# Wider moving operand for the attention value matmuls, with a padded value buffer and a new PSUM layout, and a reordering of score and transpose work in the TensorE attention loop

A Trainium2 kernel in raw Bass, reviewed for correctness before it was run.

## The reference

~~~python
import numpy as np
import jax
import jax.numpy as jnp
def _softmax(x, axis=-1):
    return jax.nn.softmax(x, axis=axis)
def _gelu(x):
    return jax.nn.gelu(x, approximate=True)
def _silu(x):
    return jax.nn.silu(x)
def _sigmoid(x):
    return jax.nn.sigmoid(x)
def _layernorm(x, axis=-1, eps=1e-05):
    m = jnp.mean(x, axis=axis, keepdims=True)
    v = jnp.var(x, axis=axis, keepdims=True)
    return (x - m) / jnp.sqrt(v + eps)
def _scatter_add(tgt, idx, src, axis=0):
    return tgt.at[idx].add(src)
def _segment_sum(src, seg, n):
    return jax.ops.segment_sum(src, seg, n)
kernel_name = 'mk_xattn_ffn_d1_seqx_r8_200a4c'
def setup_inputs(seed: int=0):
    np.random.seed(seed)
    _w = jnp.asarray
    def _rec_inputs():
        import jax
        import jax.numpy as jnp
        _rk = jax.random.key(seed)
        x = -0.0002928 + 1 * jax.random.normal(jax.random.fold_in(_rk, 1), (4, 256, 128), jnp.float32)
        _lenS = 256 - jax.random.randint(jax.random.fold_in(_rk, 7), (4,), 0, max(1, 256 // 4) + 1, jnp.int32)
        _lenS2 = 256 - jax.random.randint(jax.random.fold_in(_rk, 8), (4,), 0, max(1, 256 // 4) + 1, jnp.int32)
        _ctx_1024P = jax.random.normal(jax.random.fold_in(_rk, 11), (4, 16, 128), jnp.float32)
        _ctx_1024c = jax.random.dirichlet(jax.random.fold_in(_rk, 511), 0.3 * jnp.ones((16,), jnp.float32), (4, 256))
        _ctx_1024t = jnp.einsum('bsk,bkd->bsd', _ctx_1024c, _ctx_1024P)
        _ctx_1024t = _ctx_1024t * jax.lax.rsqrt(jnp.mean(jnp.square(_ctx_1024t)) + 1e-12) * 0.953939
        ctx_1024 = -1.39393e-06 + 0.999914 * (_ctx_1024t + 0.3 * jax.random.normal(jax.random.fold_in(_rk, 611), (4, 256, 128), jnp.float32))
        return (x, ctx_1024)
    x, ctx_1024 = _rec_inputs()
    def _L0_xattn_setup():
        import jax, jax.numpy as jnp
        import numpy as np
        N_HEAD = 16
        MAX_SEQ_LEN = 256
        RATIO = 1
        NEG_INF = -jnp.inf
        def make_alibi_bias(n_head: int, max_seq_len: int, ratio: int) -> jnp.ndarray:
            s = jnp.arange(max_seq_len)[None, :] * ratio
            t = jnp.arange(max_seq_len * ratio)[:, None]
            bias = (s - t).astype(jnp.float32)
            bias = jnp.where(bias > 0, NEG_INF, bias)
            m = jnp.cumprod(jnp.full((n_head,), 2.0 ** (-8.0 / n_head), dtype=jnp.float32))
            return bias[None, :, :] * m[:, None, None]
        key = jax.random.key(seed)
        kq, kk, kv = jax.random.split(key, 3)
        B, T, D = (2, 256, 128)
        return {'q': jax.random.normal(kq, (B, T, D), dtype=jnp.float32), 'k': jax.random.normal(kk, (B, T, D), dtype=jnp.float32), 'v': jax.random.normal(kv, (B, T, D), dtype=jnp.float32)}
    _L0_xattn_all = _L0_xattn_setup()
    _L0_xattn_in = {k: v for k, v in _L0_xattn_all.items() if k in ()}
    del _L0_xattn_all
    def _L0_ffn_setup():
        import jax, jax.numpy as jnp
        import numpy as np
        HIDDEN = 128
        FFN = 512
        NUM_EXPERTS = 8
        TOP_K = 2
        BATCH, SEQ = (2, 256)
        key = jax.random.key(seed)
        ks = jax.random.split(key, 6)
        s_h = 1.0 / np.sqrt(HIDDEN)
        s_f = 1.0 / np.sqrt(FFN)
        return {'hidden_states': jax.random.normal(ks[0], (BATCH, SEQ, HIDDEN), jnp.float32), 'gate_w': jax.random.uniform(ks[1], (HIDDEN, NUM_EXPERTS), jnp.float32, -s_h, s_h), 'gate_b': jax.random.uniform(ks[2], (NUM_EXPERTS,), jnp.float32, -s_h, s_h), 'w1': jax.random.uniform(ks[3], (NUM_EXPERTS, HIDDEN, FFN), jnp.float32, -s_h, s_h), 'w3': jax.random.uniform(ks[4], (NUM_EXPERTS, HIDDEN, FFN), jnp.float32, -s_h, s_h), 'w2': jax.random.uniform(ks[5], (NUM_EXPERTS, FFN, HIDDEN), jnp.float32, -s_f, s_f)}
    _L0_ffn_all = _L0_ffn_setup()
    _L0_ffn_in = {k: v for k, v in _L0_ffn_all.items() if k in ('gate_w', 'gate_b', 'w1', 'w3', 'w2')}
    del _L0_ffn_all
    return {'x': x, 'ctx_1024': ctx_1024, 'L0_ffn_gate_w': _L0_ffn_in['gate_w'], 'L0_ffn_gate_b': _L0_ffn_in['gate_b'], 'L0_ffn_w1': _L0_ffn_in['w1'], 'L0_ffn_w3': _L0_ffn_in['w3'], 'L0_ffn_w2': _L0_ffn_in['w2']}
def reference(x, ctx_1024, L0_ffn_gate_w, L0_ffn_gate_b, L0_ffn_w1, L0_ffn_w3, L0_ffn_w2):
    import jax
    import jax.numpy as jnp
    def _L0_xattn_ref(q, k, v):
        import jax, jax.numpy as jnp
        import numpy as np
        N_HEAD = 16
        MAX_SEQ_LEN = 256
        RATIO = 1
        NEG_INF = -jnp.inf
        def make_alibi_bias(n_head: int, max_seq_len: int, ratio: int) -> jnp.ndarray:
            s = jnp.arange(max_seq_len)[None, :] * ratio
            t = jnp.arange(max_seq_len * ratio)[:, None]
            bias = (s - t).astype(jnp.float32)
            bias = jnp.where(bias > 0, NEG_INF, bias)
            m = jnp.cumprod(jnp.full((n_head,), 2.0 ** (-8.0 / n_head), dtype=jnp.float32))
            return bias[None, :, :] * m[:, None, None]
        B, T, D = q.shape
        S = k.shape[1]
        H = N_HEAD
        dh = D // H
        qh = q.reshape(B, T, H, dh).transpose(0, 2, 1, 3)
        kh = k.reshape(B, S, H, dh).transpose(0, 2, 1, 3)
        vh = v.reshape(B, S, H, dh).transpose(0, 2, 1, 3)
        scores = jnp.einsum('bhtd,bhsd->bhts', qh, kh) / jnp.sqrt(jnp.float32(dh))
        bias = make_alibi_bias(H, MAX_SEQ_LEN, RATIO)[:, -T:, -S:]
        attn = jax.nn.softmax(scores + bias[None], axis=-1)
        out = jnp.einsum('bhts,bhsd->bhtd', attn, vh)
        return out.transpose(0, 2, 1, 3).reshape(B, T, D)
    def _L0_ffn_ref(hidden_states, gate_w, gate_b, w1, w3, w2):
        import jax, jax.numpy as jnp
        import numpy as np
        HIDDEN = 128
        FFN = 512
        NUM_EXPERTS = 8
        TOP_K = 2
        BATCH, SEQ = (2, 256)
        B, S, D = hidden_states.shape
        T = B * S
        x = hidden_states.reshape(T, D)
        logits = x @ gate_w + gate_b
        probs = jax.nn.softmax(logits.astype(jnp.float32), axis=-1)
        top_w, top_idx = jax.lax.top_k(probs, TOP_K)
        top_w = top_w / jnp.sum(top_w, axis=-1, keepdims=True)
        combine = jnp.zeros((T, NUM_EXPERTS), jnp.float32)
        combine = combine.at[jnp.arange(T)[:, None], top_idx].set(top_w)
        combine = combine.astype(x.dtype)
        h = jax.nn.silu(jnp.einsum('td,edf->tef', x, w1)) * jnp.einsum('td,edf->tef', x, w3)
        out_e = jnp.einsum('tef,efd->ted', h, w2)
        out = jnp.einsum('ted,te->td', out_e, combine)
        return out.reshape(B, S, D)
    x = x + _L0_xattn_ref(_layernorm(x, axis=-1), ctx_1024, ctx_1024)
    x = x + _L0_ffn_ref(_layernorm(x, axis=-1), L0_ffn_gate_w, L0_ffn_gate_b, L0_ffn_w1, L0_ffn_w3, L0_ffn_w2)
    return x
_drawn_inputs = setup_inputs
def setup_inputs(seed=0):
    import zlib
    import numpy as np
    out = dict(_drawn_inputs(seed))
    spreads = {}
    factors = {'L0_ffn_gate_b': 4.325}
    for name, (base, spread) in spreads.items():
        noise = np.random.default_rng([zlib.crc32(name.encode()), seed]).standard_normal(out[name].shape)
        drawn = base * np.exp(spread * noise) if base else spread * noise
        out[name] = jnp.asarray(drawn.astype(out[name].dtype))
    for name, factor in factors.items():
        out[name] = (out[name] * factor).astype(out[name].dtype)
    return out
~~~

## The kernel before

This version passed the check below.

Parts that the change does not touch are left out, as marked.

~~~python
from contextlib import ExitStack
import numpy as np
import concourse.bass as bass
from concourse import mybir
P = 128
BATCH, SEQ, D = 4, 256, 128
HEADS, HEAD_DIM = 16, 8
EXPERTS, FFN, TOP_K = 8, 512, 2
EPS = 1e-5
TILES = BATCH * SEQ // P
TPB = SEQ // P
GROUPS = HEADS // 4
ROWS = 32
QK_COLS = 3 * HEAD_DIM
MAX_COL = QK_COLS + 4
VCOLS = HEAD_DIM + 1
HALF = HEADS // 2
SCORE_COLS = SEQ + P
FT = FFN // P
TOKENS = BATCH * SEQ
SLOTS = P
SLOT_TILES = TOP_K * TOKENS // SLOTS + EXPERTS - 1
SEEN = TOKENS - SEQ
EARLY = -(-(TOP_K * SEEN - EXPERTS * (SLOTS - 1)) // SLOTS)
LATER = SLOT_TILES - EARLY
PAD_TILES = SLOT_TILES - TOP_K * TOKENS // SLOTS
PADS = EXPERTS + PAD_TILES
SLOT_ROWS = EXPERTS * TOKENS + PAD_TILES * SLOTS
WEIGHT_COL, TARGET_COL = D, D + 1
TOKEN_COL = D + 2
ROW = D + 3
DIRECT = 2
STORED = SLOT_TILES - DIRECT
UP_BUFFERS = 6
UP_ROWS = D * 2 * FFN // SEQ
ROUNDS = tuple((TPB * b, TPB * (b + 1)) for b in range(BATCH))
NEVER = 3e38
def constants():
    def high(a):
        bits = np.ascontiguousarray(a, np.float32).view(np.uint32).astype(np.uint64)
        return ((bits + 0x800) & 0xFFFFF000).astype(np.uint32).view(np.float32)
    slope = np.cumprod(np.full(HEADS, 2.0 ** (-8.0 / HEADS), np.float32), dtype=np.float32)
    token = np.arange(SEQ, dtype=np.float32).reshape(TPB, P).T[:, :, None]
    q = np.zeros((P, TPB, HEADS, 8), np.float32)
    k = np.zeros((P, TPB, HEADS, 8), np.float32)
    down = (-token * slope).astype(np.float32)
    q[..., 0], q[..., 1] = high(slope), slope - high(slope)
# ... lines 48 to 70 left out
def build(nc, x, ctx_in, gate_w, gate_b, w2, up_w, consts, route, every_token, out, slots, results):
    F32, F32R, BF16 = mybir.dt.float32, mybir.dt.float32r, mybir.dt.bfloat16
    I32 = mybir.dt.int32
    ALU, ACT, AX = mybir.AluOpType, mybir.ActivationFunctionType, mybir.AxisListType
    ds = bass.ds
    with ExitStack() as stack:
        def sb(name, shape, dt=F32):
            return stack.enter_context(nc.sbuf_tensor(name, shape, dt))
        def sem(name):
            return stack.enter_context(nc.semaphore(name))
        n_const = TPB * HEADS * 8
        cf = sb("cf", [P, 3 * P + 2 * n_const])
        ident = cf[:, 0:P]
# ... lines 84 to 87 left out
        x_in = tokens[:, 0].rearrange("p (t d) -> p t d", d=D)
        x_norm = tokens[:, 1].rearrange("p (t d) -> p t d", d=D)
        q_nat = tokens[:, 2].rearrange("p (n r) -> p n r", r=ROWS)
        k_nat = tokens[:, 3].rearrange("p (n r) -> p n r", r=ROWS)
        k_in = sb("k_in", [P, TPB, D])
        gate_sb = sb("gate_sb", [P, EXPERTS])
        bias_sb = sb("bias_sb", [P, EXPERTS])
        w_down = sb("w_down", [P, EXPERTS * FFN])
        w_up = [sb(f"w_up{i}", [P, 2 * FFN]) for i in range(UP_BUFFERS)]
        n_shared = EXPERTS + 3 * EXPERTS * EXPERTS + LATER
        rc = sb("rc", [P, P + n_shared + TILES * TOP_K + PADS + TILES])
        token_no = sb("token_no", [P, TOKENS])
        bn = sb("bn", [P, TILES, 6])
        stats = sb("stats", [P, TILES * 2])
        veps = sb("veps", [P, TILES])
        power = sb("power", [P, TILES])
        rstd = sb("rstd", [P, TILES])
        qk_t = sb("qk_t", [P, GROUPS, 2, SEQ], F32R)
        q_max_t = sb("q_max_t", [P, GROUPS, SEQ], F32R)
        neg_max = sb("neg_max", [P, TPB, 4])
        max_nat = sb("max_nat", [P, TPB, 4, ROWS])
        nothing = sb("nothing", [P, 1])
        unused_silu = sb("unused_silu", [P, 1])
        zeros = sb("zeros", [P, TPB * D])
        v_nat = [sb(f"v_nat{i}", [P, TPB, HEADS, VCOLS]) for i in range(2)]
        probs = [[sb(f"probs{i}{h}", [P, 2, SCORE_COLS]) for h in range(2)] for i in range(2)]
        neg_mean = sb("neg_mean", [P, TILES])
        shift = sb("shift", [P, TILES])
        o_nat = [sb(f"o_nat{i}", [P, TPB, HALF, VCOLS]) for i in range(2)]
        r_den = sb("r_den", [P, TPB, HALF])
        attn = sb("attn", [P, TPB, HALF, HEAD_DIM])
        x_mid = sb("x_mid", [P, TILES, D])
        pads = sb("pads", [P, PADS, ROW])
        xm = sb("xm", [P, TILES, TOP_K, ROW])
        xt = sb("xt", [P, TOKENS])
        logits = sb("logits", [P, TILES, EXPERTS])
        top = sb("top", [P, TILES, 8])
        rest = sb("rest", [P, TILES, EXPERTS])
        before_b = sb("before_b", [P, P], BF16)
        ones_b = sb("ones_b", [P, P], BF16)
        chosen = sb("chosen", [P, TILES, EXPERTS], BF16)
        best = sb("best", [P, TILES, 8])
        others = sb("others", [P, TILES, EXPERTS])
        is_best = sb("is_best", [P, TILES, EXPERTS])
        ratio = sb("ratio", [P, TILES])
        bottom = sb("bottom", [P, TILES])
        limits = sb("limits", [P, 3])
        place = sb("place", [P, len(ROUNDS), TPB + 1, EXPERTS])
        own_place = sb("own_place", [P, TILES, EXPERTS])
# ... lines 137 to 161 left out
        banks = stack.enter_context(nc.psum_tensor("banks", [P, 8, 512], F32))
        s1 = banks[:, 0:2]
        s2 = [banks[:, 2:4], banks[:, 4:6]]
        pv = banks[:, 6]
        misc = banks[:, 7]
        g_ps = [banks[:, 0], banks[:, 1]]
        u_ps = [banks[:, 2], banks[:, 3]]
        y_ps = banks[:, 6, 0:D]
        xs_ps = banks[:, 5, 0:SLOTS]
        sums_ps = [banks[:, 4], banks[:, 7]]
        at = P
        first_slot = rc[:, at:at + EXPERTS]
        at += EXPERTS
        full, begun, up_to = (rc[:, at + i * EXPERTS * EXPERTS:at + (i + 1) * EXPERTS * EXPERTS]
                              .rearrange("p (e f) -> p e f", e=EXPERTS) for i in range(3))
        at += 3 * EXPERTS * EXPERTS
        tile_no = rc[:, at:at + LATER]
        at += LATER
        targets = rc[:, at:at + TILES * TOP_K].rearrange("p (t k) -> p t k", k=TOP_K)
        at += TILES * TOP_K
        unused = rc[:, at:at + PADS]
        own_token = rc[:, at + PADS:at + PADS + TILES]
        def round_logits(r):
            lo, hi = ROUNDS[r]
            return misc[:, SEQ:SEQ + (hi - lo) * EXPERTS].rearrange("p (t e) -> p t e", e=EXPERTS)
        def round_ranks(r):
            lo, hi = ROUNDS[r]
            bank = banks[:, 0] if r == BATCH - 2 else misc
            return bank[:, SEQ:SEQ + (hi - lo + 1) * EXPERTS]\
                .rearrange("p (t e) -> p t e", e=EXPERTS)
        k_rows = k_nat[:, :, 0:QK_COLS].rearrange("p n (r c) -> p n r c", c=HEAD_DIM)
        first_s1 = ((s1, banks[:, 5:7]), (banks[:, 2:4], s1), (banks[:, 5:7],))
        heads_out = pv[:, 0:TPB * HALF * VCOLS].rearrange("p (t h c) -> p t h c", t=TPB, c=VCOLS)
        def diagonal(bank):
            return bank.rearrange("p (a b) -> p a b", b=SEQ)[:, :, 0:P]
        const_in = sem("const_in")
        first_in = sem("first_in")
        k_loaded = sem("k_loaded")
        rest_in = sem("rest_in")
        gate_in = sem("gate_in")
        w_in = sem("w_in")
        route_in = sem("route_in")
        x1_ready = sem("x1_ready")
        q_high = sem("q_high")
        pads_zeroed = sem("pads_zeroed")
        pads_ready = sem("pads_ready")
        pads_in = sem("pads_in")
        slots_out = [sem(f"slots_out{i}") for i in range(2)]
        xs_in = [sem(f"xs_in{t}") for t in range(SLOT_TILES)]
        y_out = sem("y_out")
        tokens_in = sem("tokens_in")
        results_zeroed = sem("results_zeroed")
        y_in = [sem(f"y_in{i}") for i in range(TILES // TPB)]
        out_sem = sem("out_sem")
        dve_chain = sem("dve_chain")
        pool_chain = sem("pool_chain")
        masks_ready = sem("masks_ready")
# ... lines 219 to 223 left out
        stacked = sem("stacked")
        stack_kept = sem("stack_kept")
        s1_done = [sem(f"s1_done{i}") for i in range(2)]
        max_done = [sem(f"max_done{i}") for i in range(2)]
        max_split = sem("max_split")
        max_turned = sem("max_turned")
        q_max_ready = sem("q_max_ready")
        s2_done = [sem(f"s2_done{i}") for i in range(2)]
        exp_done = [sem(f"exp_done{i}") for i in range(2)]
        pv_done = [sem(f"pv_done{i}") for i in range(2)]
        pv_kept = sem("pv_kept")
# ... lines 235 to 262 left out
        sums_done = sem("sums_done")
        def after(n):
            return n + 1
        block = stack.enter_context(nc.Block())
        LAST = BATCH - 1
        @block.sync
        def _(sp):
# ... lines 270 to 328 left out
            sp.wait_ge(rows_ready, 2)
            sp.wait_ge(slots_out[1], 16 * TOP_K * SEQ // P)
            for t in range(EARLY, SLOT_TILES):
                load_slots([t])
# ... lines 333 to 343 left out
        def _(pe):
            for s in pv_done:
                pe.sem_inc(s, 1)
            def stack_group(g, bank):
                for nat, at in ((q_nat, 0), (k_nat, SEQ)):
                    for t in range(TPB):
                        src = nat[:, t * HEADS + 4 * g:t * HEADS + 4 * g + 4, :]
                        last = nc.tensor.transpose(bank[:, at + t * P:at + (t + 1) * P],
                                                   src.rearrange("p h r -> p (h r)"), ident)
                last.then_inc(stacked, 1)
            def masked(banks_, mask):
# ... lines 355 to 360 left out
            def wide_for_maxima(g, half, s1):
                for j in range(2):
                    q, k = qk_t[rows_of(half, j), g, 0, :], qk_t[rows_of(half, j), g, 1, :]
                    nc.tensor.matmul(s1[:, j, P:P + SEQ], q[:, P:SEQ], k[:, 0:SEQ],
                                     start=False, stop=False, skip_group_check=True)
            def narrow_for_maxima(g, half, s1):
# ... lines 367 to 371 left out
            def wide_for_exp(g, half):
                for j in range(2):
                    q, k = q_max_t[rows_of(half, j), g, :], qk_t[rows_of(half, j), g, 1, :]
                    nc.tensor.matmul(s2[half][:, j, 0:SEQ], k[:, 0:P], q[:, 0:SEQ],
                                     start=False, stop=False, skip_group_check=True)
            def narrow_for_exp(g, half):
                for j in range(2):
                    q, k = q_max_t[rows_of(half, j), g, :], qk_t[rows_of(half, j), g, 1, :]
                    last = nc.tensor.matmul(s2[half][:, j, SEQ:SEQ + P], k[:, P:SEQ], q[:, P:SEQ],
                                            start=False, stop=True, skip_group_check=True)
                last.then_inc(s2_done[half], 1)
            def scores_for_maxima(g, half, s1=s1):
                masked(s1, cb[:, 1, :])
                wide_for_maxima(g, half, s1)
                narrow_for_maxima(g, half, s1)
            def scores_for_exp(g, half):
                masked(s2[half], cb[:, 2, :])
                wide_for_exp(g, half)
                narrow_for_exp(g, half)
            def scores_for_both(exp_g, half, max_g):
                masked(s2[half], cb[:, 2, :])
                masked(s1, cb[:, 1, :])
                wide_for_exp(exp_g, half)
                wide_for_maxima(max_g, 1 - half, s1)
                narrow_for_exp(exp_g, half)
                narrow_for_maxima(max_g, 1 - half, s1)
            def values(n, half):
                b, g = n // GROUPS, n % GROUPS
                for j in range(2):
                    h = 4 * g + 2 * half + j
                    own, p = v_nat[b % 2][:, :, h, :], probs[g % 2][half][:, j]
                    out_h = heads_out[:, :, h % HALF, :]
                    nc.tensor.matmul(out_h[:, 0], p[:, 0:P], own[:, 0], start=True, stop=True,
                                     skip_group_check=True)
                    nc.tensor.matmul(out_h[:, 1], p[:, P:SEQ], own[:, 0], start=True, stop=False,
                                     skip_group_check=True)
                    last = nc.tensor.matmul(out_h[:, 1], p[:, SEQ:SCORE_COLS], own[:, 1],
                                            start=False, stop=True, skip_group_check=True)
                last.then_inc(pv_done[half], 1)
            def turn_max():
                for t in range(TPB):
                    last = nc.tensor.transpose(misc[:, t * P:(t + 1) * P],
                                               max_nat[:, t].rearrange("p h r -> p (h r)"), ident)
                last.then_inc(max_turned, 1)
            def turn_x(r, at=0):
                lo, hi = ROUNDS[r]
                for t in range(lo, hi):
                    last = nc.tensor.transpose(misc[:, at + (t - lo) * P:at + (t - lo + 1) * P],
                                               xm[:, t, 0, 0:D], ident)
                last.then_inc(x_turned, 1)
            def gate(r):
                lo, hi = ROUNDS[r]
                for t in range(lo, hi):
                    last = nc.tensor.matmul(round_logits(r)[:, t - lo, :],
                                            xt[:, t * P:(t + 1) * P], gate_sb[:],
                                            start=True, stop=True, skip_group_check=True)
# ... lines 428 to 452 left out
            pe.wait_ge(masks_ready, 1)
            pe.wait_ge(stack_kept, 1)
            scores_for_maxima(0, 0)
            stack_group(2, banks[:, 3])
            stack_group(3, banks[:, 4])
            scores_for_maxima(0, 1, first_s1[0][1])
            pe.wait_ge(stack_kept, 3)
            scores_for_maxima(1, 0, first_s1[1][0])
            pe.wait_ge(max_done[0], 1)
            scores_for_maxima(1, 1, first_s1[1][1])
            pe.wait_ge(stack_kept, GROUPS)
            keep_clock(4)
            pe.wait_ge(max_split, 1)
            turn_max()
            pe.wait_ge(max_done[1], 1)
            scores_for_maxima(2, 0, first_s1[2][0])
            keep_clock(4)
            pe.wait_ge(max_done[0], 2)
            pe.wait_ge(q_max_ready, 1)
            scores_for_exp(0, 0)
# ... lines 473 to 475 left out
            keep_clock(6)
            pe.wait_ge(max_done[0], 3)
            scores_for_exp(0, 1)
            def sequence(b, last_one):
                for g in range(GROUPS):
                    n = 4 * b + g
                    more = [not last_one or g + ahead < GROUPS for ahead in range(4)]
                    if more[1]:
                        pe.wait_ge(q_max_ready, n + 2)
                        pe.wait_ge(exp_done[0], after(n + 1))
                        if more[2]:
                            pe.wait_ge(max_done[0], n + 3)
                            pe.wait_ge(max_done[1], n + 2)
                            scores_for_both((g + 1) % GROUPS, 0, (g + 2) % GROUPS)
                        else:
                            scores_for_exp((g + 1) % GROUPS, 0)
                    if not last_one and g == 1:
                        pe.wait_ge(q_nat_ready, b + 2)
                        pe.wait_ge(k_nat_ready, b + 2)
                        stack_group(0, misc)
                    if more[1] and not more[3]:
                        pe.wait_ge(exp_done[1], after(n + 1))
                        scores_for_exp((g + 1) % GROUPS, 1)
                    if last_one and g == 1:
                        pe.wait_ge(x_kept, LAST)
                        gate(LAST - 1)
                    if g % 2 == 0:
                        pe.wait_ge(pv_kept, after(2 * b + g // 2))
                    pe.wait_ge(v_ready, b + 1)
                    pe.wait_ge(exp_done[0], after(n + 1))
                    values(n, 0)
                    if more[2]:
                        pe.wait_ge(max_split, n + 3)
                        pe.wait_ge(stack_kept, GROUPS * BATCH if last_one else n + 4)
                        if last_one and g == 1:
                            pe.wait_ge(logits_kept, LAST)
                        if 0 < b < LAST and g == 1:
                            pe.wait_ge(x_norm_ready, b)
                            turn_x(b - 1, SEQ)
                        if 0 < b < LAST and g == 2:
                            gate(b - 1)
                        if 0 < b < LAST and g == 3:
                            pe.wait_ge(chosen_ready, b)
                            rank(b - 1)
                        turn_max()
                    if more[1] and more[3]:
                        pe.wait_ge(exp_done[1], after(n + 1))
                        pe.wait_ge(max_done[1], n + 3)
                        pe.wait_ge(stack_kept, n + 4)
                        scores_for_both((g + 1) % GROUPS, 1, (g + 3) % GROUPS)
                    pe.wait_ge(exp_done[1], after(n + 1))
                    values(n, 1)
                    if not last_one and g:
                        pe.wait_ge(q_max_ready, n + 3)
                        if b and g == 1:
                            pe.wait_ge(x_kept, b)
                        if b and g == 2:
                            pe.wait_ge(logits_kept, b)
                        if b and g == 3:
                            pe.wait_ge(ranks_kept, b)
                        stack_group(g, misc)
                    if last_one and g == 1:
                        pe.wait_ge(chosen_ready, LAST)
                        pe.wait_ge(max_done[1], GROUPS * BATCH)
                        rank(LAST - 1)
                    if last_one and g == 0:
                        pe.wait_ge(q_max_ready, n + 3)
                        pe.wait_ge(x_norm_ready, LAST)
                        turn_x(LAST - 1)
            def turn_slots(t):
                pe.wait_ge(xs_in[t], 16)
                if t:
                    pe.wait_ge(xst_done, t)
                nc.tensor.transpose(xs_ps, xs[:, t, 0:D], ident).then_inc(xs_turned, 1)
# ... lines 550 to 576 left out
            def down(t):
                own = pe.value_load(tile_weights[0:1, t:t + 1], min_val=0,
                                    max_val=(EXPERTS - 1) * FFN)
                pe.wait_ge(mul_done, t + 1)
                if t:
                    pe.wait_ge(y_done, t)
                for j in range(FT):
                    last = nc.tensor.matmul(y_ps, hid[t % 2][:, j * P:(j + 1) * P],
                                            w_down[:, ds(own + j * D, D)],
                                            start=j == 0, stop=j == FT - 1,
                                            skip_group_check=True)
# ... lines 588 to 591 left out
            keep_clock(30)
            pe.wait_ge(pv_kept, after(2 * BATCH))
            pe.wait_ge(ranks_kept, LAST)
            turn_slots(0)
# ... lines 596 to 634 left out
        def _(act):
            for s in (*exp_done, pv_kept):
                act.sem_inc(s, 1)
            act.dma_start(cf[:], consts).then_inc(const_in, 16)
            act.wait_ge(k_loaded, 16)
            k_src = k_in[:].rearrange("p n (h c) -> p (n h) c", c=HEAD_DIM)
            nc.scalar.activation(k_rows[:, :, 2, :].bitcast(F32R), k_src, ACT.Copy)
            nc.scalar.activation(k_rows[:, :, 0, :].bitcast(F32R), k_src, ACT.Copy)
# ... lines 643 to 645 left out
            def keep_stack(g, bank, count):
                act.wait_ge(stacked, count)
                nc.scalar.activation(qk_t[:, g].rearrange("p a t -> p (a t)"), bank,
                                     ACT.Copy).then_inc(stack_kept, 1)
            def exponentials(g, half, n):
                g %= GROUPS
                act.wait_ge(s2_done[half], n + 1)
                if n >= 2:
                    act.wait_ge(pv_done[half], after(n - 1))
                nc.scalar.activation(probs[g % 2][half][:], s2[half][:, :, 0:SCORE_COLS], ACT.Exp)\
                    .then_inc(exp_done[half], 1)
            for g, bank in enumerate((misc, banks[:, 2], banks[:, 3], banks[:, 4])):
                keep_stack(g, bank, g + 1)
            for half in range(2):
                exponentials(0, half, 0)
            def queries_high(b):
                act.wait_ge(stacked, GROUPS * b)
                act.wait_ge(x1_ready, 1)
                src = x_norm[:, TPB * b:TPB * (b + 1), :].rearrange("p n (h c) -> p (n h) c",
                                                                    c=HEAD_DIM)
                rows = q_nat[:, :, 0:QK_COLS].rearrange("p n (r c) -> p n r c", c=HEAD_DIM)
                nc.scalar.activation(rows[:, :, 0:2, :].bitcast(F32R),
                                     src.unsqueeze(2).broadcast_to([P, TPB * HEADS, 2, HEAD_DIM]),
                                     ACT.Copy).then_inc(q_high, 1)
            def normalised(b):
# ... lines 671 to 675 left out
            def keep_sums(b, grp):
                act.wait_ge(pv_done[1], after(GROUPS * b + 2 * grp + 2))
                act.wait_ge(attn_done[grp], after(b))
                nc.scalar.activation(o_nat[grp][:], heads_out, ACT.Copy).then_inc(pv_kept, 1)
            def sequence(b, last_one):
                for g in range(GROUPS):
                    n = 4 * b + g
                    if last_one and g == GROUPS - 1:
                        nc.scalar.activation(unused_silu[:], nothing[:], ACT.Silu)
                    else:
# ... lines 686 to 695 left out
                    if not last_one:
                        keep_stack(g, misc, n + GROUPS + 1)
                    if 0 < b < LAST and g == 3:
                        gate_exponentials(b - 1)
# ... lines 700 to 748 left out
            for t in range(EARLY, SLOT_TILES):
                silu_gate(t)
                if t + 1 < SLOT_TILES:
                    keep_slots(t + 1)
        @block.gpsimd
        def _(pool):
            pool_steps = [0]
            def link(ins):
                pool_steps[0] += 1
                ins.then_inc(pool_chain, 1)
                pool.wait_ge(pool_chain, pool_steps[0])
            def none(n):
                return zeros[:, 0:n * HEAD_DIM].rearrange("p (n c) -> p n c", c=HEAD_DIM)
            k_src = k_in[:].rearrange("p n (h c) -> p (n h) c", c=HEAD_DIM)
            def low_keys():
                nc.gpsimd.tensor_tensor(k_rows[:, :, 1, :].bitcast(F32R), k_src,
                                        k_rows[:, :, 0, :], ALU.subtract).then_inc(k_nat_ready, 1)
            def keys(b):
                pool.wait_ge(k_loaded, 16 * b + 16)
                nc.gpsimd.tensor_tensor(k_rows[:, :, 2, :].bitcast(F32R), k_src,
                                        none(TPB * HEADS), ALU.add)
                link(nc.gpsimd.tensor_tensor(k_rows[:, :, 0, :].bitcast(F32R), k_src,
                                             none(TPB * HEADS), ALU.add))
                low_keys()
            def value_columns(b):
                pool.wait_ge(k_loaded, 16 * b + 16)
                if b > 1:
                    pool.wait_ge(pv_done[1], after(GROUPS * (b - 1)))
                for t in range(TPB):
                    src = k_in[:, t].rearrange("p (h c) -> p h c", c=HEAD_DIM)
                    last = nc.gpsimd.tensor_tensor(v_nat[b % 2][:, t, :, 0:HEAD_DIM], src,
                                                   none(HEADS), ALU.add)
                last.then_inc(v_ready, 1)
            def inverse_root(tiles, count):
                pool.wait_ge(var_ready, count)
                if count < 3 or count == BATCH + 2:
                    nc.gpsimd.tensor_tensor(rstd[:, tiles], veps[:, tiles], power[:, tiles],
                                            ALU.pow).then_inc(rstd_ready, 1)
                    return
                link(nc.gpsimd.tensor_tensor(rstd[:, tiles], veps[:, tiles], power[:, tiles],
                                             ALU.pow))
                nc.gpsimd.tensor_tensor(shift[:, tiles], neg_mean[:, tiles], rstd[:, tiles],
                                        ALU.mult).then_inc(rstd_ready, 1)
            nc.gpsimd.memset(power[:], -0.5)
            link(nc.gpsimd.memset(zeros[:], 0.0))
            inverse_root(slice(0, TPB), 1)
            pool.wait_ge(k_high, 1)
            low_keys()
            for own in v_nat:
                nc.gpsimd.memset(own[:, :, :, HEAD_DIM:VCOLS], 1.0)
            inverse_root(slice(TPB, TILES), 2)
            value_columns(0)
            nc.gpsimd.memset(pads[:], 0.0).then_inc(pads_zeroed, 1)
            nc.gpsimd.memset(ones_b[:], 1.0).then_inc(pool_chain, 1)
            pool_steps[0] += 1
            def scatter(t):
                for k in range(TOP_K):
                    nc.gpsimd.indirect_dma_start(
                        out=slots, out_offset=bass.IndirectOffsetOnAxis(place_i[:, t, k:k + 1], 0),
                        in_=xm[:, t, k, :], in_offset=None)\
                        .then_inc(slots_out[t * P // SEEN], 16)
            def places_given(r):
                pool.wait_ge(placed, r + 1)
                pool.wait_ge(payload_ready, r + 1)
                pool.wait_ge(x_copied[r], 16 if r < LAST else 1)
            for b in range(LAST):
                pool.wait_ge(stacked, GROUPS * (b + 1))
                keys(b + 1)
                value_columns(b + 1)
                if b:
                    inverse_root(slice(TPB * (b - 1), TPB * b), b + 2)
            pool.wait_ge(pads_in, 16 * (EXPERTS + 1))
            places_given(0)
            for t in range(*ROUNDS[0]):
# ... lines 823 to 835 left out
            for t in range(STORED):
                pool.wait_ge(y_done, t + 1)
                nc.gpsimd.indirect_dma_start(
                    out=results, out_offset=bass.IndirectOffsetOnAxis(
                        xs[:, t, TARGET_COL:TARGET_COL + 1].bitcast(I32), 0),
                    in_=y[:, t, :], in_offset=None).then_inc(y_out, 16)
        @block.vector
        def _(dve):
# ... lines 844 to 850 left out
            var = stats[:].rearrange("p (t c) -> p t c", c=2)[:, :, 1]
            def tile_sums(src, tiles):
                for t in tiles:
                    last = nc.vector.bn_stats(bn[:, t, :], src[:, t, :])
                link(last)
            def moments(tiles, scale):
                for t in tiles:
                    last = nc.vector.bn_aggr(stats[:, 2 * t:2 * t + 2], bn[:, t, :])
                link(last)
                at = slice(tiles[0], tiles[-1] + 1)
                if scale == 1.0:
                    mean = stats[:].rearrange("p (t c) -> p t c", c=2)[:, at, 0]
                    nc.vector.tensor_scalar(neg_mean[:, at], mean, -1.0, None, ALU.mult)
                nc.vector.tensor_scalar(veps[:, at], var[:, at], EPS, scale, ALU.add, ALU.mult)\
                    .then_inc(var_ready, 1)
            nc.vector.memset(nothing[:], 0.0)
# ... lines 867 to 870 left out
            tile_sums(x_in, range(0, TPB))
            moments(range(0, TPB), float(HEAD_DIM))
            dve.wait_ge(const_in, 16)
            nc.vector.tensor_copy(q_nat[:, :, QK_COLS:ROWS], q_const)
# ... lines 875 to 883 left out
            def queries(b_next):
                src = x_norm[:, ds(TPB * b_next, TPB), :].rearrange("p n (h c) -> p (n h) c",
                                                                    c=HEAD_DIM)
                rows = q_nat[:, :, 0:QK_COLS].rearrange("p n (r c) -> p n r c", c=HEAD_DIM)
                twice = [P, TPB * HEADS, 2, HEAD_DIM]
                link(nc.vector.tensor_tensor(
                    rows[:, :, 0:2, :].bitcast(F32R), src.unsqueeze(2).broadcast_to(twice),
                    nothing[:, 0:1].unsqueeze(2).unsqueeze(3).broadcast_to(twice), ALU.add))
                nc.vector.tensor_tensor(rows[:, :, 2, :].bitcast(F32R), src, rows[:, :, 0, :],
                                        ALU.subtract).then_inc(q_nat_ready, 1)
            def queries_low(b_next):
                src = x_norm[:, ds(TPB * b_next, TPB), :].rearrange("p n (h c) -> p (n h) c",
                                                                    c=HEAD_DIM)
                rows = q_nat[:, :, 0:QK_COLS].rearrange("p n (r c) -> p n r c", c=HEAD_DIM)
                dve.wait_ge(q_high, b_next)
                nc.vector.tensor_tensor(rows[:, :, 2, :].bitcast(F32R), src, rows[:, :, 0, :],
                                        ALU.subtract).then_inc(q_nat_ready, 1)
            def maxima(half, count, s1=s1):
# ... lines 902 to 905 left out
                nc.vector.tensor_reduce(neg_max[:, 0, hs], s1[:, :, 0:P], AX.X, ALU.max,
                                        negate=True)
                return nc.vector.tensor_reduce(neg_max[:, 1, hs], s1[:, :, P:P + SEQ], AX.X,
                                               ALU.max, negate=True).then_inc(max_done[half], 1)
            def split_maxima(count):
                if not (isinstance(count, int) and count == 1):
                    dve.wait_ge(max_turned, count - 1)
                dve.wait_ge(max_done[0], count)
                dve.wait_ge(max_done[1], count)
                link(nc.vector.tensor_tensor(max_nat[:, :, :, MAX_COL].bitcast(F32R), neg_max[:],
                                             nothing[:, 0:1].unsqueeze(2)
                                             .broadcast_to([P, TPB, 4]), ALU.add))
                nc.vector.tensor_tensor(max_nat[:, :, :, MAX_COL + 1].bitcast(F32R), neg_max[:],
                                        max_nat[:, :, :, MAX_COL], ALU.subtract)\
                    .then_inc(max_split, 1)
            def place_maxima(g, count):
                dve.wait_ge(max_turned, count)
                dve.wait_ge(stack_kept, count)
                nc.vector.tensor_tensor(q_max_t[:, g, :], misc[:, 0:SEQ],
                                        qk_t[:, g, 0, :].bitcast(F32), ALU.add)\
                    .then_inc(q_max_ready, 1)
            def finish_heads(b, grp):
                dve.wait_ge(pv_kept, after(2 * b + grp + 1))
                o = o_nat[grp]
                link(nc.vector.reciprocal(r_den[:], o[:, :, :, HEAD_DIM]))
                nc.vector.tensor_tensor(
                    attn[:], o[:, :, :, 0:HEAD_DIM],
                    r_den[:].unsqueeze(3).broadcast_to([P, TPB, HALF, HEAD_DIM]), ALU.mult)\
                    .then_inc(attn_done[grp], 1)
            def add_residual(b, grp):
                dve.wait_ge(attn_done[grp], after(b + 1))
                cols = slice(grp * HALF * HEAD_DIM, (grp + 1) * HALF * HEAD_DIM)
                return nc.vector.tensor_tensor(
# ... lines 939 to 1014 left out
            def give_places(r):
# ... lines 1016 to 1019 left out
                nc.vector.tensor_tensor(place[:, r, 0:hi - lo + 1], round_ranks(r),
                                        before.unsqueeze(1).broadcast_to([P, hi - lo + 1, EXPERTS]),
                                        ALU.add).then_inc(ranks_kept, 1)
                dve.wait_ge(ranks_kept, r + 1)
                nc.vector.tensor_tensor(own_place[:, ts], place[:, r, 0:hi - lo], chosen[:, ts],
# ... lines 1025 to 1090 left out
            def sequence(b, last_one):
                for g in range(GROUPS):
# ... lines 1093 to 1095 left out
                    if not last_one and g == 0:
                        dve.wait_ge(stacked, 4 * b + GROUPS)
                    if more[2]:
                        maxima(1, n + 3)
# ... lines 1100 to 1189 left out
_INS = ["x", "ctx_1024", "L0_ffn_gate_w", "L0_ffn_gate_b", "L0_ffn_w1", "L0_ffn_w3", "L0_ffn_w2"]
def kernel(**inputs):
# ... lines 1192 to 1203 left out
    args = [nc.dram_tensor(name, a.shape, mybir.dt.from_np(a.dtype), kind="ExternalInput").ap()
            for name, a in arrays.items()]
    out = nc.dram_tensor("out", (TOKENS, D), mybir.dt.float32, kind="ExternalOutput").ap()
    slots = nc.dram_tensor("slots", (SLOT_ROWS, ROW), mybir.dt.float32, kind="Internal").ap()
    results = nc.dram_tensor("results", (TOP_K * TOKENS + PADS * SLOTS, D), mybir.dt.float32,
# ... lines 1209 to 1213 left out
~~~

## The change

Each probabilities-times-values matmul now streams 128 moving columns instead of nine, so the array does longer, denser work and its clock stays up. The value buffer is padded with ones so that every head can read 128 columns from its own start. Each head's unwanted columns land where later heads overwrite them. In the group loop the half-1 scores are issued before the maxima transpose, so TensorE works while VectorE is still splitting the maxima.

~~~diff
--- before.py
+++ after.py
@@ -13,8 +13,11 @@
 ROWS = 32
 QK_COLS = 3 * HEAD_DIM
 MAX_COL = QK_COLS + 4
 VCOLS = HEAD_DIM + 1
+MOVING = P
+VALUE_COLS = (HEADS - 1) * VCOLS + MOVING
+OUT_COLS = SEQ // 4 * 3
 HALF = HEADS // 2
 SCORE_COLS = SEQ + P
 FT = FFN // P
 TOKENS = BATCH * SEQ
@@ -108,9 +111,9 @@
         max_nat = sb("max_nat", [P, TPB, 4, ROWS])
         nothing = sb("nothing", [P, 1])
         unused_silu = sb("unused_silu", [P, 1])
         zeros = sb("zeros", [P, TPB * D])
-        v_nat = [sb(f"v_nat{i}", [P, TPB, HEADS, VCOLS]) for i in range(2)]
+        v_nat = [sb(f"v_nat{i}", [P, TPB, VALUE_COLS]) for i in range(2)]
         probs = [[sb(f"probs{i}{h}", [P, 2, SCORE_COLS]) for h in range(2)] for i in range(2)]
         neg_mean = sb("neg_mean", [P, TILES])
         shift = sb("shift", [P, TILES])
         o_nat = [sb(f"o_nat{i}", [P, TPB, HALF, VCOLS]) for i in range(2)]
@@ -190,9 +193,10 @@
             return bank[:, SEQ:SEQ + (hi - lo + 1) * EXPERTS]\
                 .rearrange("p (t e) -> p t e", e=EXPERTS)
         k_rows = k_nat[:, :, 0:QK_COLS].rearrange("p n (r c) -> p n r c", c=HEAD_DIM)
         first_s1 = ((s1, banks[:, 5:7]), (banks[:, 2:4], s1), (banks[:, 5:7],))
-        heads_out = pv[:, 0:TPB * HALF * VCOLS].rearrange("p (t h c) -> p t h c", t=TPB, c=VCOLS)
+        sums_out = pv[:, 0:TPB * OUT_COLS].rearrange("p (t c) -> p t c", t=TPB)
+        heads_out = sums_out[:, :, 0:HALF * VCOLS].rearrange("p t (h c) -> p t h c", c=VCOLS)
         def diagonal(bank):
             return bank.rearrange("p (a b) -> p a b", b=SEQ)[:, :, 0:P]
         const_in = sem("const_in")
         first_in = sem("first_in")
@@ -398,10 +402,11 @@
             def values(n, half):
                 b, g = n // GROUPS, n % GROUPS
                 for j in range(2):
                     h = 4 * g + 2 * half + j
-                    own, p = v_nat[b % 2][:, :, h, :], probs[g % 2][half][:, j]
-                    out_h = heads_out[:, :, h % HALF, :]
+                    at, to = h * VCOLS, h % HALF * VCOLS
+                    own, p = v_nat[b % 2][:, :, at:at + MOVING], probs[g % 2][half][:, j]
+                    out_h = sums_out[:, :, to:to + MOVING]
                     nc.tensor.matmul(out_h[:, 0], p[:, 0:P], own[:, 0], start=True, stop=True,
                                      skip_group_check=True)
                     nc.tensor.matmul(out_h[:, 1], p[:, P:SEQ], own[:, 0], start=True, stop=False,
                                      skip_group_check=True)
@@ -503,8 +508,13 @@
                         pe.wait_ge(pv_kept, after(2 * b + g // 2))
                     pe.wait_ge(v_ready, b + 1)
                     pe.wait_ge(exp_done[0], after(n + 1))
                     values(n, 0)
+                    if more[1] and more[3]:
+                        pe.wait_ge(exp_done[1], after(n + 1))
+                        pe.wait_ge(max_done[1], n + 3)
+                        pe.wait_ge(stack_kept, n + 4)
+                        scores_for_both((g + 1) % GROUPS, 1, (g + 3) % GROUPS)
                     if more[2]:
                         pe.wait_ge(max_split, n + 3)
                         pe.wait_ge(stack_kept, GROUPS * BATCH if last_one else n + 4)
                         if last_one and g == 1:
@@ -517,13 +527,8 @@
                         if 0 < b < LAST and g == 3:
                             pe.wait_ge(chosen_ready, b)
                             rank(b - 1)
                         turn_max()
-                    if more[1] and more[3]:
-                        pe.wait_ge(exp_done[1], after(n + 1))
-                        pe.wait_ge(max_done[1], n + 3)
-                        pe.wait_ge(stack_kept, n + 4)
-                        scores_for_both((g + 1) % GROUPS, 1, (g + 3) % GROUPS)
                     pe.wait_ge(exp_done[1], after(n + 1))
                     values(n, 1)
                     if not last_one and g:
                         pe.wait_ge(q_max_ready, n + 3)
@@ -775,10 +780,12 @@
                 if b > 1:
                     pool.wait_ge(pv_done[1], after(GROUPS * (b - 1)))
                 for t in range(TPB):
                     src = k_in[:, t].rearrange("p (h c) -> p h c", c=HEAD_DIM)
-                    last = nc.gpsimd.tensor_tensor(v_nat[b % 2][:, t, :, 0:HEAD_DIM], src,
-                                                   none(HEADS), ALU.add)
+                    heads = v_nat[b % 2][:, t, 0:HEADS * VCOLS].rearrange("p (h c) -> p h c",
+                                                                          c=VCOLS)
+                    last = nc.gpsimd.tensor_tensor(heads[:, :, 0:HEAD_DIM], src, none(HEADS),
+                                                   ALU.add)
                 last.then_inc(v_ready, 1)
             def inverse_root(tiles, count):
                 pool.wait_ge(var_ready, count)
                 if count < 3 or count == BATCH + 2:
@@ -794,9 +801,9 @@
             inverse_root(slice(0, TPB), 1)
             pool.wait_ge(k_high, 1)
             low_keys()
             for own in v_nat:
-                nc.gpsimd.memset(own[:, :, :, HEAD_DIM:VCOLS], 1.0)
+                nc.gpsimd.memset(own[:], 1.0)
             inverse_root(slice(TPB, TILES), 2)
             value_columns(0)
             nc.gpsimd.memset(pads[:], 0.0).then_inc(pads_zeroed, 1)
             nc.gpsimd.memset(ones_b[:], 1.0).then_inc(pool_chain, 1)
~~~

## The check

The check is the build for the chip, then a run in the instruction-level simulator with its race detector on. The run must end, and the outputs must be finite and agree with the reference within bounds. The ways it can end:

A. it passes
B. a data race: two accesses to the same memory (SBUF, PSUM or DRAM) that nothing orders, a PSUM bank conflict among them
C. a semaphore race: a wait that different increments can meet, or an increment or clear that is not ordered with a wait and can change what the wait sees
D. deadlock or hang: instructions wait on each other for ever, whether the build finds the cycle, the simulator stops, or the run times out
E. NaN or inf turns up in an output or on the way
F. wrong values: finite, but they differ from the reference by more than the check allows
G. a read of memory that was never written or still holds another tile's data, or an access out of bounds
H. the build refuses the kernel: no space, an operand or instruction that the hardware rules do not allow, or a check of the builder such as low-precision accumulation
I. the chip stops the program with an error

## The review, before the run

**Bounds.** `VALUE_COLS` = 15·9 + 128 = 263, and head 15 reads columns 135..262, which just fits. In PSUM `to` is at most 7·9 = 63, so a write ends at column 190, below `OUT_COLS` = 192. `sums_out` uses 2·192 = 384 of bank 6's 512 fp32 columns. `t=0` never spills into `t=1`, and no matmul crosses the bank.

**Overwriting order.** Head h now writes columns 9h..9h+127, which covers the slots of later heads. The result stands only if heads run upwards within each set of eight. `h = 4 * g + 2 * half + j` with `values(n, 0)` before `values(n, 1)` gives 0,1,2,3 and then 4..7. Head h+1 starts at 9(h+1), so it never touches a finished head. `keep_sums` reads only after `pv_done[1]` of the odd group, and the next even group waits for `pv_kept`.

**Accumulation bits.** `start=True` clears the bits of all of bank 6. The only open accumulation is `out_h[:, 1]`. Its two matmuls are adjacent and cover the same 128 columns, so the second adds where the first set the bits. The Trainium skill's PSUM page says that only bits are cleared, so finished heads keep their data.

**Uninitialised reads.** `memset(own[:], 1.0)` fills all 263 columns of both buffers. That supplies the padding and the ones column. The discarded products are finite. `heads_out` reads columns 0..71 of each block, all written.

**Reuse of `v_nat`.** From b = 2 on, `value_columns(b)` waits `pv_done[1]` at 4(b−1)+1, which covers every value matmul of batch b−2. The padding is never rewritten.

**Same-engine overwrite on GpSimd.** The memset used to touch only column 8 of each head, disjoint from the value columns. Now it writes the bytes that `value_columns(0)` writes, with no `link` between them. `inverse_root(slice(TPB, TILES), 2)` returns without a link, and neither `var_ready` nor `k_loaded` covers the memset. Program order on one engine is all that remains.

Both writes split by partition in the same way, so the same Q7 core writes each byte in order. The skill's GPSIMD page warns about reads of partitions that a different core wrote, which is not this case. The visible `link` calls all protect a read after a write. The earlier version already relied on a later Pool completion implying the earlier memset, through `v_ready`. Batch 1 has the link inside `keys(1)` in between. This place deserves the least trust: a detector that demands a semaphore even for same-engine write-after-write would report it.

**Moved `scores_for_both`.** It carries its own waits:
- `exp_done[1]` at n+2 frees `s2[1]`.
- `max_done[1]` at n+3 frees `s1`.
- `stack_kept` at n+4 provides the keys of group n+3.
- `q_max_t` of group n+1 is covered by `q_max_ready` n+2 earlier in the trip.

None of these depends on the `turn_max` it now precedes. `max_split` n+3 itself needs `max_done[1]` n+3, and ACT's `exp_done[1]` and `stack_kept` values come from work already issued in trip g−1 or at the top of this trip. No cycle appears. On the last batch the block runs only at g = 0, where n+4 = 16.

**Lost implication.** `s1_done[0]` no longer implies `max_split` n+3. `maxima(0, n+4)` overwrites `neg_max`, so it needs another order behind the second read in `split_maxima`. `place_maxima`, issued between the two, still waits for `max_turned` explicitly, and TensorE raises that only behind its own wait for `max_split`.

**Bank 7 (`misc`).** `turn_x`, `gate`, `rank` and `turn_max` keep their order and waits, and `stack_group` still waits `q_max_ready` and the `*_kept` semaphores. The moved block touches only banks 0, 1, 4 and 5. `rank(LAST - 1)` in bank 0 runs at last-batch g = 1, where the moved block is absent.

**Space and build.** `v_nat` grows by 1904 bytes per partition in total, and the visible buffers leave room. The new views have at most three free dimensions, and fp32 matmuls with 128 moving columns are legal.

**Numerics.** The nine kept columns use the same products as before.

Chances: A 0.63, B 0.27, C 0.01, D 0.03, E 0.01, F 0.02, G 0.01, H 0.02, I 0.00.

Forecast: A.

## The result

The version failed with a data race.

~~~text
RaceCondition: Single-core race (core 0)
WRITE(v_nat0) without proper synchronization with prior op WRITE(v_nat0) which is Pool instruction #10, but this WRITE is only synchronized with Pool instructions through #8.
Prior Instruction I-3382 :  PL Memset out=[dt.float32@v_nat0_set:[[526, 128], [1, 526]]] mode=Const constant=1065353216 
Current Instruction I-3387 :  PL TensorTensor wait:S[k_loaded]>=16 out=[dt.float32@v_nat0_set:[[526, 128], [9, 16], [1, 8]]] in=[dt.float32@k_in_set:[[256, 128], [1, 128]], dt.float32@zeros_set:[[256, 128], [1, 128]]] op=AluOpType.add 
~~~

## The repair

A later version passed the same check. Against the failing version:

~~~diff
--- before.py
+++ after.py
@@ -796,19 +796,19 @@
                                              ALU.pow))
                 nc.gpsimd.tensor_tensor(shift[:, tiles], neg_mean[:, tiles], rstd[:, tiles],
                                         ALU.mult).then_inc(rstd_ready, 1)
             nc.gpsimd.memset(power[:], -0.5)
             link(nc.gpsimd.memset(zeros[:], 0.0))
             inverse_root(slice(0, TPB), 1)
             pool.wait_ge(k_high, 1)
             low_keys()
             for own in v_nat:
-                nc.gpsimd.memset(own[:], 1.0)
+                link(nc.gpsimd.memset(own[:], 1.0))
             inverse_root(slice(TPB, TILES), 2)
             value_columns(0)
             nc.gpsimd.memset(pads[:], 0.0).then_inc(pads_zeroed, 1)
             nc.gpsimd.memset(ones_b[:], 1.0).then_inc(pool_chain, 1)
             pool_steps[0] += 1
             def scatter(t):
                 for k in range(TOP_K):
                     nc.gpsimd.indirect_dma_start(
                         out=slots, out_offset=bass.IndirectOffsetOnAxis(place_i[:, t, k:k + 1], 0),
~~~

## Why

**The fault.** In the earlier version, `nc.gpsimd.memset(own[:, :, :, HEAD_DIM:VCOLS], 1.0)` wrote only column 8 of each head. `value_columns` wrote columns 0 to 7 of each head. The two GpSimd writes shared no byte, so no order was needed.

The change makes it `nc.gpsimd.memset(own[:], 1.0)`. The buffer is now `[P, TPB, VALUE_COLS]`, and 2·263 = 526 elements per partition, which is the `[1, 526]` run in the tool's prior instruction. `value_columns(0)` then writes 16 heads of 8 elements at a step of 9, the `[9, 16], [1, 8]` pattern of the current instruction. All 128 of its elements lie inside the memset's range, so the pair has become an overlapping write after write.

**What should have ordered them.** In code order GpSimd issues:
- the two memsets, which increment nothing;
- `inverse_root(slice(TPB, TILES), 2)`, which for count 2 takes the early return: it waits on `var_ready`, increments `rstd_ready`, and has no `link`;
- `value_columns(0)`, which waits `k_loaded` at 16·0 + 16 = 16 and skips the `pv_done` wait, since b is not above 1.

The message shows that last wait, `S[k_loaded]>=16`, on the current instruction. The wait stands before the `t` loop, so this is the `t = 0` write of batch 0. `k_loaded` reports the load of `k_in` and says nothing of the memset.

The detector therefore finds the value write ordered only behind Pool instructions through #8, while the memset is #10. It did not accept GpSimd's issue order here. Which source line #8 is remains unsettled, because the numbering does not match a plain count of the visible Pool instructions.

**The repair.** `link(nc.gpsimd.memset(own[:], 1.0))` increments `pool_chain` and makes GpSimd wait for the new count. Only the `zeros` memset is linked before it, so the two memsets take counts 2 and 3. GpSimd passes the waits at 2 and 3 only once those memsets have signalled completion, and only then reaches `value_columns(0)`. This adds a real order between the two writes, so it does more than silence the check. Later links stay consistent, since `pool_steps` advances with every visible increment.

For `v_nat1` the link may be more than the detector needs. `keys(1)` contains a link before `value_columns(1)`, and the message's wording "through #8" suggests that waiting on a later Pool instruction covers earlier ones. A single link after both memsets might also do. Neither variant was run.

**Not involved.** `MOVING`, `OUT_COLS`, `sums_out`, the wider matmuls in `values` and the moved `scores_for_both` block are untouched by the repair, and the repaired version passed the same check with them in place. The full-width memset made the two writes overlap; `VALUE_COLS` adds the padding that this memset also fills.

## On a chip

Not settled by what is shown. The Trainium skill's GPSIMD page says that consecutive Pool instructions are no barrier between Q7 cores, but its measured hazard is a read of another core's partitions, whereas here each core would overwrite its own partitions; it says that a core starts its next instruction once it finishes its share of the last, but not whether the earlier writes have landed by then. If the memset did land last, head values would become 1.0 and the outputs would be wrong yet finite.

## The review in hindsight

The review named the exact pair, noted that `link` was missing and that neither `var_ready` nor `k_loaded` covered the memset. It called this the place of least trust, then chose A with B at 0.27.

The wrong step was to close the doubt on two grounds. The first was "Both writes split by partition in the same way, so the same Q7 core writes each byte in order." That is an argument about the silicon: the skill page supports the split by core, but does not say that the first write has landed before the second. The check runs a race detector, so the question was whether a semaphore orders the pair.

The second was "The visible `link` calls all protect a read after a write." That is true of the visible calls, but it does not show that an overlapping write needs no link. Every pair of neighbouring unlinked Pool writes visible in the earlier version touches disjoint bytes: rows 2 and 0 in `keys`, or column 8 against columns 0 to 7 here. Where a buffer is rewritten, as with `v_nat` from b = 2 on, there is a wait such as `pv_done[1]`. The passing code held no visible example of the tolerance that was assumed.

The `v_ready` precedent was a different case: there a consumer waits on a semaphore raised by a later Pool instruction. Between the memset and the value write, GpSimd waits on no Pool completion at or after the memset.

## What to carry to other kernels

When an initialising write is widened, list every later write to the same buffer and ask whether the two still touch disjoint bytes; on GpSimd, as here, unsynchronised order that was harmless for disjoint writes becomes a race once they overlap. This race detector reported an overlapping write after write on one engine, GpSimd, so look for a semaphore that the first write raises on completion and the second waits on. Without a wait on the write or a drain, a sequencer-only increment issued after it does not show that the write has finished. A wait on an unrelated producer, such as a DMA load, does not count.
